# A change to a kernel

A Trainium2 kernel in raw Bass. Each change is traced through the code before it is run; then its result is given, and at the end why.

## The inputs

From the reference program:

~~~python
kernel_name = 'mk_seq_postln_d1_jaxref_r8_4de9b0'
~~~

The reference program's inputs, by name, type and shape:

~~~text
L0_attn_x: float32 [8, 512, 128]
L0_attn_w_qkv: float32 [3072, 128]
L0_attn_w_out: float32 [128, 1024]
L0_attn_b_out: float32 [128]
L0_attn_ln_g: float32 [64]
L0_attn_ln_b: float32 [64]
L0_attn_w1: float32 [16, 64]
L0_attn_b1: float32 [16]
L0_attn_w2: float32 [1, 16]
L0_attn_b2: float32 [1]
L0_ffn_g1: float32 [128]
L0_ffn_Wq: float32 [128, 128]
L0_ffn_Wdkv: float32 [128, 64]
L0_ffn_Wuk: float32 [64, 128]
L0_ffn_Wuv: float32 [64, 128]
L0_ffn_Wo: float32 [128, 128]
L0_ffn_g2: float32 [128]
L0_ffn_gate_w: float32 [128, 8]
L0_ffn_w1: float32 [8, 128, 256]
L0_ffn_w2: float32 [8, 256, 128]
~~~

## The kernel

This version passes the check below. Parts that the changes do not touch are left out, as marked.

~~~python
from contextlib import ExitStack
import numpy as np
import concourse.bass as bass
from concourse import mybir
ALU = mybir.AluOpType
ACT = mybir.ActivationFunctionType
AX = mybir.AxisListType.X
F32 = mybir.dt.float32
F32R = mybir.dt.float32r
BF16 = mybir.dt.bfloat16
NEG_MAX = float(np.finfo(np.float32).min)
ds = bass.ds
B, T, D = 8, 512, 128
P = 128
C = T // P
NC = B * C
H, DH = 16, 64
INNER = H * DH
NI = INNER // P
TOPK = 32
HB = P // TOPK
NH = B // HB
GH = 16
GR0 = 32
LN_EPS = 1e-5
RMS_EPS = 1e-6
MH, MD = 16, 8
LAT = 64
NG = MH // 4
R = 32
SHIFT = 3 * MD
NE, EH = 8, 256
BIG = -1e30
class Chain:
    def __init__(self, eng, sem):
        self.eng, self.sem, self.n, self.base = eng, sem, 0, 0
    def __call__(self, ins):
        self.n += 1
        ins.then_inc(self.sem, 1)
        self.eng.wait_ge(self.sem, self.base + self.n)
def head_at(k):
    return 2 * (k % (H // 2)) + k // (H // 2)
def gated_attention(nc, keep, x, xT, wqkvT, woutT, b_out, ln_g, ln_b, w1gT, b1g, w2gT, b2g):
    X, ident, mhalf, r1 = keep["X"], keep["ident"], keep["mhalf"], keep["r1"]
    ctx = ExitStack()
    with ctx:
        def sb(name, shape, dt=F32):
            return ctx.enter_context(nc.sbuf_tensor(name, shape, dt))
        def sem(name):
            return ctx.enter_context(nc.semaphore(name))
        XT = sb("XT", [P, B * T])
        WQKV = sb("WQKV", [P, 3 * INNER])
        WOUT = sb("WOUT", [P, NI, D])
# ... lines 54 to 86 left out
        GR = sb("GR", [P, NC, 2 * TOPK + 1])
        SR = sb("SR", [P, NH, T])
# ... lines 89 to 91 left out
        QK = sb("QK", [P, 2 * NI, B * TOPK])
        V = sb("V", [P, NH, INNER])
        S0 = sb("S0", [P, H, TOPK])
        mx = sb("mx", [P, 6, H])
        BD = sb("BD", [P, H, P])
        BDT = sb("BDT", [P, H, P])
        OT = sb("OT", [P, NI, P])
# ... lines 99 to 107 left out
        bank = [ctx.enter_context(nc.psum_tensor(f"a{i}", [P, 512], F32)) for i in range(8)]
# ... lines 109 to 208 left out
            def features(j):
                pe.wait_ge(ld_xT[j], 16)
                if j >= 2:
                    pe.wait_ge(f_sb, 2 * (j - 1))
                for k in range(2):
                    b = 2 * j + k
                    last = mm(bank[j % 2][DH * k:DH * k + DH, :], Wc[:, :], XT[:, T * b:T * b + T],
                              start=True, stop=True)
                last.then_inc(f_ps, 1)
# ... lines 218 to 325 left out
        def _(act):
            A = nc.scalar.activation
# ... lines 328 to 368 left out
        def _(dve):
            V_ = nc.vector
# ... lines 371 to 382 left out
            V_.tensor_copy(w2sel[32:64, :, :].rearrange("p j b -> p (j b)")[:, 1:32:10],
                           w2col[32:64, :].broadcast_to([32, 4])).then_inc(wc_ready, 1)
            dve.wait_ge(cb_ps, 1)
            V_.tensor_tensor(cbias[:, :], bank[7][0:64, 0:1], b1col[:, :], ALU.add).then_inc(wc_ready, 1)
            for j in range(B // 2):
                dve.wait_ge(g_ps, j + 1)
                V_.tensor_scalar(var[:, j, :], bank[6 + j % 2][0:64, :], LN_EPS, None, ALU.add).then_inc(g_used, 1)
            dve.wait_ge(std_ready, 1)
            own(V_.reciprocal(var[:, :, :], var[:, :, :]))
            for j in range(B // 2):
                V_.tensor_tensor(hid[:, j, :], bank[2 + j][0:64, :], var[:, j, :], ALU.mult).then_inc(hpre, 1)
            dve.wait_ge(sc_ps, 1)
            ins = V_.tensor_scalar(scores[:, :], bank[0][0:B, :], b2col[:, :], None, ALU.add)
# ... lines 396 to 404 left out
            own(V_.tensor_tensor(pos[:, :], pos[:, :], mask[:, :], ALU.mult))
            V_.tensor_scalar(slot[:, :], pos[:, :], -1.0, None, ALU.add).then_inc(slot_ready, 1)
            dve.wait_ge(slotT_ps, 1)
            V_.tensor_copy(slotT[:, :, :], bank[1][:, 0:B * C].rearrange("p (c b) -> p b c", b=B))
# ... lines 409 to 430 left out
            for i in range(NI // 2):
                dve.wait_ge(qk_ps, i + 1)
                V_.tensor_scalar(QK[:, 2 * i:2 * i + 2, :], bank[i % 4][:, :].rearrange("p (k t) -> p k t", k=2),
                                 DH ** -0.5, None, ALU.mult).then_inc(q_sb, 1)
            dve.wait_ge(vm_ps, 1)
            V_.tensor_copy(vmT[:, :, :], bank[4][:, 0:NI * B].rearrange("p (i b) -> p i b", b=B)).then_inc(vm_sb, 1)
# ... lines 437 to 473 left out
            def normalise(b):
                dve.wait_ge(rstd_ready, b + 1)
                for c in range(C):
                    i = C * b + c
                    last = V_.tensor_scalar(X[:, i, :], y[:, i, :], mv[:, i, 0:1], rs[:, i:i + 1],
                                            ALU.subtract, ALU.mult)
                return last
            for b in range(B):
                dve.wait_ge(at_ps, b + 1)
                dve.wait_ge(xb_ready, b + 1)
                V_.tensor_tensor(y[:, C * b:C * b + C, :], y[:, C * b:C * b + C, :],
                                 bank[b % 4][:, :].rearrange("p (c d) -> p c d", c=C), ALU.add).then_inc(y_ready, 1)
                dve.wait_ge(y_ready, b + 1)
                for c in range(C):
# ... lines 488 to 492 left out
                V_.tensor_scalar(ve[:, C * b:C * b + C], mv[:, C * b:C * b + C, 1], LN_EPS, None,
                                 ALU.add).then_inc(ve_ready, 1)
                if b:
                    normalise(b - 1)
            own(normalise(B - 1))
            own(V_.tensor_tensor(rs[:, :], rs[:, :], rs[:, :], ALU.mult))
            own(V_.tensor_tensor(rs[:, :], rs[:, :], mv[:, :, 1], ALU.mult))
            V_.tensor_scalar(ve[:, :], rs[:, :], RMS_EPS, None, ALU.add).then_inc(ms_ready, 1)
            dve.wait_ge(r1_ready, 1)
SCORE_STEPS, WEIGHT_STEPS = 12, 12
SCORES = ([(c, h, 2) for c in (0, 1) for h in (0, 2)] + [(c, h, 1) for c in (2, 3) for h in range(4)])
WEIGHTS = ([(c, h, 1) for c in (0, 1) for h in range(4)] + [(c, h, 2) for c in (2, 3) for h in (0, 2)])
WEIGHED = [4, 8, 10, 12]
FIRST_UNIT, UNITS_PER_SLOT = 17, 0.74
SPARE = ("turn", "attnT", "project", "tokensT", "logits", "shiftT", "keys", "queries", "nextT", "qkv")
def order_of_trip():
    steps = []
    at = {
        0: [("here", "shift", 1)],
        1: [("here", "keys", 3)],
        2: [("here", "queries", 3), ("here", "place", 3), ("here", "shiftT", 1)],
        3: [("rest", "turn", 0)],
        4: [("rest", "turn", 1)],
        5: [("rest", "turn", 2), ("ahead", "next", 0)],
        6: [("rest", "turn", 3)],
        7: [("ahead", "nextT", 0)],
        8: [("rest", "attnT", 0)],
        9: [("ahead", "qkv", 0)],
        10: [("ahead", "parts", 0), ("rest", "project", 0)],
        11: [("rest", "statistics", 0), ("ahead", "qkv", 1)],
        12: [("here", "shift", 2), ("ahead", "parts", 1)],
        13: [("ahead", "qkv", 2)],
        14: [("rest", "scale", 0), ("here", "shiftT", 2), ("ahead", "parts", 2)],
        15: [("rest", "tokensT", 0)],
        16: [("ahead", "qkv", 3), ("rest", "split", 0)],
        17: [("ahead", "parts", 3), ("rest", "logits", 0)],
        18: [("rest", "rank", 0), ("ahead", "values", 0)],
        19: [("ahead", "keys", 4)],
        20: [("ahead", "queries", 4), ("ahead", "place", 4)],
        21: [("rest", "combine", 0)],
        24: [("here", "shift", 3)],
        25: [("ahead", "keys", 5)],
        26: [("ahead", "queries", 5), ("ahead", "place", 5), ("here", "shiftT", 3)],
        30: [("ahead", "values", 1)],
        36: [("ahead", "shift", 4)],
        37: [("ahead", "keys", 6)],
        38: [("ahead", "queries", 6), ("ahead", "place", 6), ("ahead", "shiftT", 4)],
        42: [("ahead", "values", 2)],
    }
    units = [("hidden", 0)]
    for e in range(NE):
        units += [("hidden", 2 * e + 1)] + [("hidden", 2 * e + 2)] * (e + 1 < NE) + [("down", e)]
    lagging, ending = [], ["norm", "result"]
    def unit():
        if units:
            what = units.pop(0)
            steps.append(("rest",) + what)
            lagging.append([what, 0])
        for item in list(lagging):
            item[1] += 1
            if item[1] == 2:
                steps.append(("rest", {"hidden": "gate", "down": "sum"}[item[0][0]], item[0][1]))
                lagging.remove(item)
        if not units and not lagging and ending:
            steps.append(("rest", ending.pop(0), 0))
# ... lines 558 to 587 left out
def causal_attention_and_experts(nc, keep, g1, Wq, WdkvT, Wuk, Wuv, Wo, g2, gate_w, w1, w2, out):
    X, ident, identb, maskb = keep["X"], keep["ident"], keep["identb"], keep["maskb"]
    qpad, r1, mhalf, tri = keep["qpad"], keep["r1"], keep["mhalf"], keep["tri"]
    ctx = ExitStack()
    with ctx:
        def sb(name, shape, dt=F32):
            return ctx.enter_context(nc.sbuf_tensor(name, shape, dt))
        def sem(name):
            return ctx.enter_context(nc.semaphore(name))
# ... lines 597 to 606 left out
        xrT = sb("xrT", [P, T])
        qs = sb("qs", [P, C, MH, R], F32R)
        ks = sb("ks", [P, C, MH, R], F32R)
        qT = sb("qT", [P, NG, T], F32R)
        kT = sb("kT", [P, NG, T], F32R)
        va = sb("va", [P, C, MH, R])
        negmax = sb("negmax", [P, 2, C, 4])
        shift = sb("shift", [P, C, 4, 2], F32R)
        shiftT = sb("shiftT", [4 * 2, 2, T], F32R)
        prob = sb("prob", [P, 2, 4, T])
        oT = sb("oT", [P, NG, T])
        rden = sb("rden", [P, C, MH])
        attn = sb("attn", [P, C, D])
        attnT = sb("attnT", [P, T])
        x2 = sb("x2", [P, C, D])
        both_x = sb("both_x", [P, C, D])
        t = sb("t", [P, C, D])
        tT = sb("tT", [P, T])
        st2, mv2, ms2, r2 = sb("st2", [P, C, 6]), sb("mv2", [P, C, 2]), sb("ms2", [P, C]), sb("r2", [P, C])
        st3, mv3, ve3, rs3 = sb("st3", [P, C, 6]), sb("mv3", [P, C, 2]), sb("ve3", [P, C]), sb("rs3", [P, C])
        lg, ex = sb("lg", [P, C, NE]), sb("ex", [P, C, NE])
        before, equal = sb("before", [P, C, NE, NE]), sb("equal", [P, C, NE, NE])
        rank, top1 = sb("rank", [P, C, NE]), sb("top1", [P, C])
        wsum, wrec = sb("wsum2", [P, C]), sb("wrec", [P, C])
        comb = sb("comb", [P, C, NE])
        hid = sb("hid2", [P, 2, 2, T])
        tanh = sb("tanh", [P, 2, T])
        vstage = sb("vstage", [P, C, D])
        tTh, tTl = sb("tTh", [P, T], F32R), sb("tTl", [P, T], F32R)
        acc = sb("acc", [P, C, D])
        outb = sb("outb", [P, C, D])
        w1raw = prob[:, 0, :, :].rearrange("p a t -> p (a t)").rearrange("p (e h) -> p e h", e=NE)
        psS = ctx.enter_context(nc.psum_tensor("psS", [P, 2, 512], F32))
        psW = ctx.enter_context(nc.psum_tensor("psW", [P, 2, 512], F32))
        psV = ctx.enter_context(nc.psum_tensor("psV", [P, 512], F32))
        psHid = ctx.enter_context(nc.psum_tensor("psHid", [P, 512], F32))
        psY = ctx.enter_context(nc.psum_tensor("psY", [P, 512], F32))
        spare = ctx.enter_context(nc.psum_tensor("spare", [P, 512], F32))
        names = """ld_w ld_e const w_ps w_ready xr_ready spare_full spare_read v_placed qpad_in s_ps max_ready
            shift_ready shift_in st_ps exp_ready masked pv_done oT_sb both_ready ms2_ready r2_ready t_ready
            tT_split lg_shift lg_exp comb_ready hid_ps tanh_ready hid_ready y_ps y_used ve3_ready rs3_ready
            out_ready out_done own_pool own_dve steps_dve steps_pool""".split()
        s = {n: sem(n) for n in names}
        full = order_of_trip()
        kinds = [[step[1:] for step in full if step[0] in parts] for parts in
                 (("ahead",), ("here", "ahead"), ("here", "rest", "ahead"), ("here", "rest"), ("rest",))]
        uses = [sum(step[0] in SPARE for step in steps) for steps in kinds]
        def run(eng, trip, chain=None, meanwhile=None):
            trip(kinds[0], -1, 0)
            if meanwhile:
                meanwhile()
            trip(kinds[1], 0, uses[0])
            used = uses[0] + uses[1]
            if chain:
                before, chain.n = chain.base + chain.n, 0
            with eng.Fori(1, B - 1) as b:
                if chain:
                    chain.base = before + (b - 1) * OWN_PER_TRIP
                trip(kinds[2], b, used + (b - 1) * uses[2])
            used += (B - 2) * uses[2]
            if chain:
                assert chain.n == OWN_PER_TRIP, chain.n
                chain.base, chain.n = before + (B - 2) * OWN_PER_TRIP, 0
            trip(kinds[3], B - 1, used)
            trip(kinds[4], B, used + uses[3])
        def counter(steps, used):
            place = {step: used + i + 1 for i, step in enumerate(t for t in steps if t[0] in SPARE)}
            return lambda what, n=0: place[what, n]
        def wait(eng, name, count):
            if not isinstance(count, int) or count > 0:
                eng.wait_ge(s[name], count)
# ... lines 678 to 680 left out
        def _(sp):
# ... lines 682 to 691 left out
            def trip(steps, b, used):
                use = counter(steps, used)
                for what, n in steps:
                    if what == "place":
                        sp.wait_ge(s["spare_read"], use("queries", n))
                        wait(sp, "st_ps", WEIGHT_STEPS * (NG * b + n - 3))
                        for a in range(4):
                            rows = slice(R * a, R * a + R)
                            sp.dma_start(qpad[rows, 4 * (n % NG) + a, :].bitcast(F32),
                                         qT[rows, n % NG, :].bitcast(F32)).then_inc(s["qpad_in"], 16)
                    elif what == "shiftT":
                        sp.wait_ge(s["spare_read"], use("shiftT", n))
                        wait(sp, "s_ps", SCORE_STEPS * (NG * b + n + 1))
                        for a in range(4):
                            row = R * a + SHIFT
                            sp.dma_start(qpad[row:row + 2, 4 * (n % NG) + a, :].bitcast(F32),
                                         shiftT[2 * a:2 * a + 2, n % 2, :].bitcast(F32)).then_inc(s["shift_in"], 16)
                    elif what == "result":
                        sp.wait_ge(s["out_ready"], b)
                        sp.dma_start(out_v[:, ds(C * (b - 1), C), :], outb[:, :, :]).then_inc(s["out_done"], 16)
            run(sp, trip)
            sp.wait_ge(s["out_done"], 16 * B + 16)
        @block.gpsimd
        def _(pool):
# ... lines 716 to 719 left out
            own(pool.memset(ks[:, :, :, :].bitcast(F32), 0.0))
            pool.memset(ks[:, :, :, SHIFT:SHIFT + 2].bitcast(F32), 1.0).then_inc(s["const"], 1)
            pool.wait_ge(s["const"], 1)
            def trip(steps, b, used):
                use = counter(steps, used)
                m = b - 1
                for what, n in steps:
                    if what == "values":
                        pool.wait_ge(s["spare_read"], use("qkv", C - 1))
                        wait(pool, "pv_done", NG * C * b + C * n + C)
                        if not isinstance(b, int):
                            pool.sem_inc(s["steps_pool"], 1)
                        for c in range(C):
                            last = pool.tensor_copy(va[:, c, 4 * n:4 * n + 4, 0:MD],
                                                    vstage[:, c, 4 * MD * n:4 * MD * n + 4 * MD].rearrange(
                                                        "p (h m) -> p h m", m=MD))
                        last.then_inc(s["v_placed"], 1)
                    elif what == "statistics":
                        pool.wait_ge(s["ms2_ready"], m + 1)
                        pool.tensor_tensor(r2[:, :], ms2[:, :], mhalf[:, 0:C], ALU.pow).then_inc(s["r2_ready"], 1)
                        pool.wait_ge(s["spare_read"], use("project"))
                        pool.tensor_tensor(both_x[:, :, :], X[:, ds(C * m, C), :], x2[:, :, :],
                                           ALU.add).then_inc(s["both_ready"], 1)
                    elif what == "value":
                        g, kc = divmod(n, C)
                        pool.wait_ge(s["exp_ready"], WEIGHT_STEPS * (NG * b + g) + WEIGHED[kc])
                        if not isinstance(b, int):
                            pool.sem_inc(s["steps_pool"], 1)
                        blk = prob[:, n % 2, :, P * kc:P * kc + P]
                        pool.affine_select(out=blk, in_=blk, compare_op=ALU.is_ge, fill=0.0, base=0,
                                           pattern=[[0, 4], [1, P]], channel_multiplier=-1).then_inc(s["masked"], 1)
                    elif what == "norm":
                        pool.wait_ge(s["ve3_ready"], m + 1)
                        pool.tensor_tensor(rs3[:, :], ve3[:, :], mhalf[:, 0:C], ALU.pow).then_inc(s["rs3_ready"], 1)
            run(pool, trip)
        @block.tensor
        def _(pe):
            mm, tr = nc.tensor.matmul, nc.tensor.transpose
            pe.wait_ge(s["ld_w"], 16 * 6)
            mm(psS[:, 0, 0:2 * D], wd[:, :], wu[:, :, :], start=True, stop=True).then_inc(s["w_ps"], 1)
            pe.wait_ge(s["w_ready"], 1)
            def trip(steps, b, used):
                use = counter(steps, used)
                m = b - 1
                for what, n in steps:
                    if what in SPARE:
                        wait(pe, "spare_read", use(what, n) - 1)
                    if what == "nextT":
                        pe.wait_ge(s["xr_ready"], b + 2)
                        for c in range(C):
                            last = tr(spare[:, P * c:P * c + P], xr[:, c, :], ident[:, :])
                        last.then_inc(s["spare_full"], 1)
                    elif what == "qkv":
                        mm(spare[:, 0:3 * D], xrT[:, P * n:P * n + P], wqkv[:, :], start=True,
                           stop=True).then_inc(s["spare_full"], 1)
                    elif what in ("keys", "queries"):
                        stack = ks if what == "keys" else qs
                        h = 4 * (n % NG)
                        for c in range(C):
                            last = tr(spare[:, P * c:P * c + P],
                                      stack[:, c, h:h + 4, :].rearrange("p h r -> p (h r)").bitcast(F32), ident[:, :])
                        last.then_inc(s["spare_full"], 1)
                    elif what == "turn":
                        if n == 0:
                            pe.wait_ge(s["oT_sb"], NG * m + NG)
                        for g in range(NG):
                            last = tr(spare[:, P * g:P * g + P], oT[:, g, P * n:P * n + P], ident[:, :])
                        last.then_inc(s["spare_full"], 1)
                    elif what == "attnT":
                        for c in range(C):
                            last = tr(spare[:, P * c:P * c + P], attn[:, c, :], ident[:, :])
                        last.then_inc(s["spare_full"], 1)
                    elif what == "project":
                        for c in range(C):
                            last = mm(spare[:, D * c:D * c + D], attnT[:, P * c:P * c + P], wo[:, :], start=True,
                                      stop=True)
                        last.then_inc(s["spare_full"], 1)
                    elif what == "tokensT":
                        pe.wait_ge(s["t_ready"], m + 1)
                        for c in range(C):
                            last = tr(spare[:, P * c:P * c + P], t[:, c, :], ident[:, :])
                        last.then_inc(s["spare_full"], 1)
                    elif what == "logits":
                        for c in range(C):
                            last = mm(spare[:, NE * c:NE * c + NE], tT[:, P * c:P * c + P], wgate[:, :], start=True,
                                      stop=True)
                        last.then_inc(s["spare_full"], 1)
                    elif what == "hidden":
                        e, k = divmod(n, 2)
                        if n == 0:
                            pe.wait_ge(s["tT_split"], m + 1)
                        else:
                            pe.wait_ge(s["hid_ready"], 2 * NE * m + n)
                        for i, (w, v) in enumerate(((w1h, tTh), (w1h, tTl), (w1l, tTh))):
                            last = mm(psHid[:, :], w[:, e, P * k:P * k + P], v[:, :], start=(i == 0), stop=(i == 2))
                        last.then_inc(s["hid_ps"], 1)
                    elif what == "down":
                        pe.wait_ge(s["hid_ready"], 2 * NE * m + 2 * n + 2)
                        if n:
                            pe.wait_ge(s["y_used"], NE * m + n)
                        for c in range(C):
                            for k in range(2):
# ... lines 822 to 824 left out
                    elif what == "score":
# ... lines 826 to 828 left out
                        if i == 0:
                            pe.wait_ge(s["qpad_in"], 64 * (NG * b + u + 1))
                        wait(pe, "max_ready", NG * SCORE_STEPS * b + n - 1)
                        for j in range(heads):
                            dst = psS[:, n % 2, 256 * j:512]
# ... lines 834 to 838 left out
                    elif what == "shiftT":
                        pe.wait_ge(s["shift_ready"], NG * b + n + 1)
                        for c in range(C):
                            last = tr(spare[0:8, P * c:P * c + P],
                                      shift[:, c, :, :].rearrange("p a j -> p (a j)").bitcast(F32), ident[:, :])
                        last.then_inc(s["spare_full"], 1)
                    elif what == "weight":
                        g, i = divmod(n, WEIGHT_STEPS)
                        kc, first, heads = WEIGHTS[i]
                        if i == 0:
                            pe.wait_ge(s["shift_in"], 64 * (NG * b + g + 1))
                        wait(pe, "exp_ready", NG * WEIGHT_STEPS * b + n - 1)
                        q0 = min(P * kc, 256)
                        for j in range(heads):
                            last = mm(psW[:, n % 2, 256 * j:256 * j + T - q0], kT[:, g, P * kc:P * kc + P],
                                      qpad[:, 4 * g + first + j, q0:T], start=True, stop=True)
                        last.then_inc(s["st_ps"], 1)
                    elif what == "value":
                        g, kc = divmod(n, C)
                        pe.wait_ge(s["masked"], NG * C * b + n + 1)
                        if kc == 0:
                            pe.wait_ge(s["v_placed"], NG * b + g + 1)
                            wait(pe, "oT_sb", NG * b + g)
                        for a in range(4):
                            last = mm(psV[R * a:R * a + R, P * kc:T], va[:, kc, 4 * g + a, :],
                                      prob[:, n % 2, a, P * kc:T], start=(kc == 0), stop=(kc == C - 1),
                                      tile_position=(0, R * a))
                        last.then_inc(s["pv_done"], 1)
            run(pe, trip)
        @block.scalar
        def _(act):
            A = nc.scalar.activation
            def trip(steps, b, used):
                use = counter(steps, used)
                m = b - 1
                for what, n in steps:
                    if what in ("nextT", "attnT", "tokensT", "keys", "queries", "shiftT"):
                        act.wait_ge(s["spare_full"], use(what, n))
                    if what == "nextT":
                        A(xrT[:, :], spare[:, :], ACT.Copy).then_inc(s["spare_read"], 1)
                    elif what == "attnT":
                        A(attnT[:, :], spare[:, :], ACT.Copy).then_inc(s["spare_read"], 1)
                    elif what == "keys":
                        wait(act, "st_ps", WEIGHT_STEPS * (NG * b + n - 3))
                        A(kT[:, n % NG, :], spare[:, :], ACT.Copy).then_inc(s["spare_read"], 1)
                    elif what == "queries":
                        wait(act, "qpad_in", 64 * (NG * b + n - 3))
                        A(qT[:, n % NG, :], spare[:, :], ACT.Copy).then_inc(s["spare_read"], 1)
                    elif what == "shiftT":
                        wait(act, "shift_in", 64 * (NG * b + n - 1))
                        A(shiftT[:, n % 2, :], spare[0:8, :], ACT.Copy).then_inc(s["spare_read"], 1)
                    elif what == "tokensT":
                        A(tTh[:, :], spare[:, :], ACT.Copy)
                        A(tT[:, :], spare[:, :], ACT.Copy).then_inc(s["spare_read"], 1)
                    elif what == "combine":
                        act.wait_ge(s["lg_shift"], m + 1)
                        A(ex[:, :, :], lg[:, :, :], ACT.Exp).then_inc(s["lg_exp"], 1)
                    elif what == "hidden":
                        act.wait_ge(s["hid_ps"], 2 * NE * m + n + 1)
                        A(tanh[:, n % 2, :], psHid[:, :], ACT.Tanh, scale=0.5).then_inc(s["tanh_ready"], 1)
                    elif what == "heads":
                        act.wait_ge(s["pv_done"], NG * C * b + C * n + C)
                        if n == 0 and ("turn", 0) in steps:
                            act.wait_ge(s["spare_full"], use("turn", C - 1))
                        A(oT[:, n, :], psV[:, :], ACT.Copy).then_inc(s["oT_sb"], 1)
                    elif what == "weight":
                        g, i = divmod(n, WEIGHT_STEPS)
                        kc, first, heads = WEIGHTS[i]
                        if n == 0 and isinstance(b, int) and b == 0:
                            act.wait_ge(s["w_ready"], 2)
                        if first == 0:
                            wait(act, "pv_done", NG * C * b + C * g + kc - 1)
                        act.wait_ge(s["st_ps"], NG * WEIGHT_STEPS * b + n + 1)
                        skip = P * kc - min(P * kc, 256)
                        width = T - P * kc
                        src = psW[:, n % 2, :].rearrange("p (j t) -> p j t", j=heads)[:, :, skip:skip + width]
                        A(prob[:, kc % 2, first:first + heads, P * kc:T], src, ACT.Exp).then_inc(s["exp_ready"], 1)
            run(act, trip)
        @block.vector
        def _(dve):
            V = nc.vector
            own = Chain(dve, s["own_dve"])
            def trip(steps, b, used):
                use = counter(steps, used)
                m = b - 1
                for what, n in steps:
                    if what == "next":
                        for c in range(C):
                            last = V.tensor_scalar(xr[:, c, :], X[:, ds(C * (b + 1) + c, 1), :],
                                                   r1[:, ds(C * (b + 1) + c, 1)], None, ALU.mult)
                        last.then_inc(s["xr_ready"], 1)
                    elif what == "parts":
                        dve.wait_ge(s["spare_full"], use("qkv", n))
                        if n == 0:
                            wait(dve, "v_placed", NG * (b + 1))
                        q, k = (spare[:, D * i:D * i + D].rearrange("p (h m) -> p h m", m=MD) for i in range(2))
                        V.tensor_copy(qs[:, n, :, 0:MD], q)
                        own(V.tensor_copy(ks[:, n, :, 0:MD], k))
                        V.tensor_copy(vstage[:, n, :], spare[:, 2 * D:3 * D])
                        V.tensor_copy(qs[:, n, :, MD:2 * MD], qs[:, n, :, 0:MD].bitcast(F32))
                        V.tensor_copy(ks[:, n, :, 2 * MD:3 * MD], ks[:, n, :, 0:MD].bitcast(F32))
                        V.tensor_tensor(qs[:, n, :, 2 * MD:3 * MD], q, qs[:, n, :, 0:MD].bitcast(F32), ALU.subtract)
                        V.tensor_tensor(ks[:, n, :, MD:2 * MD], k, ks[:, n, :, 0:MD].bitcast(F32),
                                        ALU.subtract).then_inc(s["spare_read"], 1)
                    elif what == "maximum":
                        u, i = divmod(n, SCORE_STEPS)
                        c, first, heads = SCORES[i]
                        dve.wait_ge(s["s_ps"], NG * SCORE_STEPS * b + n + 1)
                        src = psS[:, n % 2, :].rearrange("p (j t) -> p j t", j=heads)[:, :, 0:P * (c + 1)]
                        V.tensor_reduce(negmax[:, u % 2, c, first:first + heads], src, AX, ALU.max,
                                        negate=True).then_inc(s["max_ready"], 1)
                    elif what == "shift":
                        dve.wait_ge(s["max_ready"], SCORE_STEPS * (NG * b + n + 1))
                        own(V.tensor_copy(shift[:, :, :, 0], negmax[:, n % 2, :, :]))
                        V.tensor_tensor(shift[:, :, :, 1], negmax[:, n % 2, :, :], shift[:, :, :, 0].bitcast(F32),
                                        ALU.subtract).then_inc(s["shift_ready"], 1)
                    elif what == "turn":
                        dve.wait_ge(s["spare_full"], use("turn", n))
                        src = spare[:, :].rearrange("p (h r) -> p h r", r=R)
                        own(V.reciprocal(rden[:, n, :], src[:, :, MD]))
                        V.tensor_tensor(attn[:, n, :].rearrange("p (h m) -> p h m", m=MD), src[:, :, 0:MD],
                                        rden[:, n, :].unsqueeze(2).broadcast_to([P, MH, MD]),
                                        ALU.mult).then_inc(s["spare_read"], 1)
                    elif what == "statistics":
                        dve.wait_ge(s["spare_full"], use("project"))
                        V.tensor_tensor(x2[:, :, :], X[:, ds(C * m, C), :],
                                        spare[:, :].rearrange("p (c d) -> p c d", d=D),
                                        ALU.add).then_inc(s["spare_read"], 1)
                        dve.wait_ge(s["spare_read"], use("project"))
                        for c in range(C):
                            last = V.bn_stats(st2[:, c, :], x2[:, c, :])
# ... lines 970 to 975 left out
                        V.scalar_tensor_tensor(out=ms2[:, :], in0=ms2[:, :], scalar=RMS_EPS, in1=mv2[:, :, 1],
                                               op0=ALU.add, op1=ALU.add).then_inc(s["ms2_ready"], 1)
                    elif what == "scale":
                        dve.wait_ge(s["r2_ready"], m + 1)
                        for c in range(C):
                            last = V.tensor_scalar(t[:, c, :], x2[:, c, :], r2[:, c:c + 1], None, ALU.mult)
                        last.then_inc(s["t_ready"], 1)
                    elif what == "split":
                        dve.wait_ge(s["spare_read"], use("tokensT"))
                        V.tensor_tensor(tTl[:, :], tT[:, :], tTh[:, :].bitcast(F32),
                                        ALU.subtract).then_inc(s["tT_split"], 1)
                    elif what == "rank":
                        dve.wait_ge(s["spare_full"], use("logits"))
                        V.tensor_copy(lg[:, :, :], spare[:, 0:C * NE].rearrange("p (c e) -> p c e", e=NE)
                                      ).then_inc(s["spare_read"], 1)
                        dve.wait_ge(s["spare_read"], use("logits"))
                        other = lg[:, :, :].unsqueeze(2).broadcast_to([P, C, NE, NE])
                        this = lg[:, :, :].unsqueeze(3).broadcast_to([P, C, NE, NE])
# ... lines 994 to 1002 left out
                    elif what == "combine":
# ... lines 1004 to 1006 left out
                        own(V.tensor_reduce(wsum[:, :], rank[:, :, :], AX, ALU.add))
                        own(V.reciprocal(wrec[:, :], wsum[:, :]))
                        V.tensor_tensor(comb[:, :, :], rank[:, :, :],
                                        wrec[:, :].unsqueeze(2).broadcast_to([P, C, NE]),
                                        ALU.mult).then_inc(s["comb_ready"], 1)
                    elif what == "gate":
                        e, k = divmod(n, 2)
                        dve.wait_ge(s["tanh_ready"], 2 * NE * m + n + 1)
                        if e >= 2 and k == 0:
                            dve.wait_ge(s["y_ps"], NE * m + e - 1)
                        V.scalar_tensor_tensor(out=hid[:, e % 2, k, :], in0=tanh[:, n % 2, :], scalar=1.0,
                                               in1=psHid[:, :], op0=ALU.add, op1=ALU.mult).then_inc(s["hid_ready"], 1)
                    elif what == "sum":
                        if n == 0:
                            dve.wait_ge(s["comb_ready"], m + 1)
                            dve.wait_ge(s["both_ready"], m + 1)
                        else:
                            dve.wait_ge(s["y_used"], NE * m + n)
                        dve.wait_ge(s["y_ps"], NE * m + n + 1)
                        for c in range(C):
                            last = V.scalar_tensor_tensor(out=acc[:, c, :], in0=psY[:, D * c:D * c + D],
                                                          scalar=comb[:, c, n:n + 1],
                                                          in1=(acc if n else both_x)[:, c, :], op0=ALU.mult,
                                                          op1=ALU.add)
                        last.then_inc(s["y_used"], 1)
                    elif what == "norm":
                        dve.wait_ge(s["y_used"], NE * m + NE)
                        for c in range(C):
                            last = V.bn_stats(st3[:, c, :], acc[:, c, :])
                        own(last)
                        dve.sem_inc(s["steps_dve"], 1)
                        for c in range(C):
                            last = V.bn_aggr(mv3[:, c, :], st3[:, c, :])
                        own(last)
                        V.tensor_scalar(ve3[:, :], mv3[:, :, 1], LN_EPS, None, ALU.add).then_inc(s["ve3_ready"], 1)
                    elif what == "result":
                        dve.wait_ge(s["rs3_ready"], m + 1)
                        dve.wait_ge(s["out_done"], 16 * m + 16)
                        for c in range(C):
                            last = V.tensor_scalar(outb[:, c, :], acc[:, c, :], mv3[:, c, 0:1], rs3[:, c:c + 1],
                                                   ALU.subtract, ALU.mult)
                        last.then_inc(s["out_ready"], 1)
            dve.wait_ge(s["w_ps"], 1)
            V.tensor_scalar(wqkv[:, D:3 * D], psS[:, 0, 0:2 * D], g1c[:, :], None, ALU.mult)
            V.tensor_scalar(wqkv[:, 0:D], wqkv[:, 0:D], g1c[:, :], MD ** -0.5, ALU.mult,
                            ALU.mult).then_inc(s["w_ready"], 1)
            dve.wait_ge(s["const"], 1)
            def expert_weights():
                dve.wait_ge(s["ld_e"], 64)
                V.tensor_scalar(w1raw, w1raw, g2c[:, :], None, ALU.mult)
                V.tensor_scalar(wexp2[:, :, :, :], wexp2[:, :, :, :], 0.5, None, ALU.mult)
                V.memset(outb[:, 0, 0:1], 0.0).then_inc(s["out_done"], 16)
                own(V.tensor_scalar(wgate[:, :], wgate[:, :], g2c[:, :], None, ALU.mult))
                own(V.tensor_copy(w1h[:, :, :], w1raw))
                V.tensor_tensor(w1l[:, :, :], w1raw, w1h[:, :, :].bitcast(F32), ALU.subtract).then_inc(s["w_ready"], 1)
            run(dve, trip, own, expert_weights)
OWN_PER_TRIP = 24
PER_TRIP = 0
INPUTS = ["x", "xT", "wqkvT", "woutT", "b_out", "ln_g", "ln_b", "w1gT", "b1g", "w2gT", "b2g"]
INPUTS2 = ["g1", "Wq", "WdkvT", "Wuk", "Wuv", "Wo", "g2", "gate_w", "w1", "w2"]
def program(nc, ins, out):
    with ExitStack() as ctx:
        def sb(name, shape, dt=F32):
            return ctx.enter_context(nc.sbuf_tensor(name, shape, dt))
        keep = {
            "X": sb("X", [P, NC, D]),
            "qpad": sb("qpad", [P, MH, T], F32R),
            "ident": sb("ident", [P, P]),
            "identb": sb("identb", [P, P], BF16),
            "maskb": sb("maskb", [P, P], BF16),
            "tri": sb("tri", [P, NE, NE]),
            "r1": sb("r1", [P, NC]),
# ... lines 1079 to 1082 left out
def kernel(**inputs):
# ... lines 1084 to 1112 left out
    for name, v in laid.items():
        arrays[f"in_{name}"] = v = np.ascontiguousarray(v)
        ins[name] = nc.dram_tensor(f"in_{name}", v.shape, mybir.dt.from_np(v.dtype), kind="ExternalInput").ap()
    out = nc.dram_tensor("out", tokens.shape, F32, kind="ExternalOutput").ap()
# ... lines 1117 to 1120 left out
~~~

## The check

Each version is built for the chip and then run in the instruction-level simulator with its race detector on. The run must end, and the outputs must be finite and agree with the reference within bounds. A version can fail by a data race, a semaphore race, a deadlock, NaN or inf, wrong values, a read of memory that it has not written, or a refusal by the build. The simulator fills memory that was never written with NaN and refuses most reads of bytes that still belong to an earlier tile.

## Change 1, to the kernel above

~~~diff
--- before.py
+++ after.py
@@ -619,7 +619,7 @@
         attn = sb("attn", [P, C, D])
         attnT = sb("attnT", [P, T])
         x2 = sb("x2", [P, C, D])
-        both_x = sb("both_x", [P, C, D])
+        prod = sb("prod", [P, 2, C, D])
         t = sb("t", [P, C, D])
         tT = sb("tT", [P, T])
         st2, mv2, ms2, r2 = sb("st2", [P, C, 6]), sb("mv2", [P, C, 2]), sb("ms2", [P, C]), sb("r2", [P, C])
@@ -643,7 +643,7 @@
         psY = ctx.enter_context(nc.psum_tensor("psY", [P, 512], F32))
         spare = ctx.enter_context(nc.psum_tensor("spare", [P, 512], F32))
         names = """ld_w ld_e const w_ps w_ready xr_ready spare_full spare_read v_placed qpad_in s_ps max_ready
-            shift_ready shift_in st_ps exp_ready masked pv_done oT_sb both_ready ms2_ready r2_ready t_ready
+            shift_ready shift_in st_ps exp_ready masked pv_done oT_sb high_ready prod_ready prod_used both_ready ms2_ready r2_ready t_ready
             tT_split lg_shift lg_exp comb_ready hid_ps tanh_ready hid_ready y_ps y_used ve3_ready rs3_ready
             out_ready out_done own_pool own_dve steps_dve steps_pool""".split()
         s = {n: sem(n) for n in names}
@@ -738,7 +738,8 @@
                         pool.wait_ge(s["ms2_ready"], m + 1)
                         pool.tensor_tensor(r2[:, :], ms2[:, :], mhalf[:, 0:C], ALU.pow).then_inc(s["r2_ready"], 1)
                         pool.wait_ge(s["spare_read"], use("project"))
-                        pool.tensor_tensor(both_x[:, :, :], X[:, ds(C * m, C), :], x2[:, :, :],
+                        wait(pool, "out_ready", m)
+                        pool.tensor_tensor(acc[:, :, :], X[:, ds(C * m, C), :], x2[:, :, :],
                                            ALU.add).then_inc(s["both_ready"], 1)
                     elif what == "value":
                         g, kc = divmod(n, C)
@@ -748,6 +749,11 @@
                         blk = prob[:, n % 2, :, P * kc:P * kc + P]
                         pool.affine_select(out=blk, in_=blk, compare_op=ALU.is_ge, fill=0.0, base=0,
                                            pattern=[[0, 4], [1, P]], channel_multiplier=-1).then_inc(s["masked"], 1)
+                    elif what == "sum":
+                        pool.wait_ge(s["both_ready"] if n == 0 else s["prod_used"], m + 1 if n == 0 else NE * m + n)
+                        pool.wait_ge(s["y_used"], NE * m + n + 1)
+                        pool.tensor_tensor(acc[:, :, :], acc[:, :, :], prod[:, n % 2, :, :],
+                                           ALU.add).then_inc(s["prod_used"], 1)
                     elif what == "norm":
                         pool.wait_ge(s["ve3_ready"], m + 1)
                         pool.tensor_tensor(rs3[:, :], ve3[:, :], mhalf[:, 0:C], ALU.pow).then_inc(s["rs3_ready"], 1)
@@ -876,6 +882,15 @@
                         act.wait_ge(s["spare_full"], use(what, n))
                     if what == "nextT":
                         A(xrT[:, :], spare[:, :], ACT.Copy).then_inc(s["spare_read"], 1)
+                    elif what == "parts":
+                        act.wait_ge(s["spare_full"], use("qkv", n))
+                        q, k = (spare[:, D * i:D * i + D].rearrange("p (h m) -> p h m", m=MD).unsqueeze(
+                            2).broadcast_to([P, MH, 2, MD]) for i in range(2))
+                        A(qs[:, n, :, 0:2 * MD].rearrange("p h (j m) -> p h j m", j=2), q, ACT.Copy)
+                        A(ks[:, n, :, :].rearrange("p h (j m) -> p h j m", j=2)[:, :, :, 0:MD], k, ACT.Copy)
+                        if n == 0:
+                            wait(act, "v_placed", NG * (b + 1))
+                        A(vstage[:, n, :], spare[:, 2 * D:3 * D], ACT.Copy).then_inc(s["high_ready"], 1)
                     elif what == "attnT":
                         A(attnT[:, :], spare[:, :], ACT.Copy).then_inc(s["spare_read"], 1)
                     elif what == "keys":
@@ -928,15 +943,8 @@
                                                    r1[:, ds(C * (b + 1) + c, 1)], None, ALU.mult)
                         last.then_inc(s["xr_ready"], 1)
                     elif what == "parts":
-                        dve.wait_ge(s["spare_full"], use("qkv", n))
-                        if n == 0:
-                            wait(dve, "v_placed", NG * (b + 1))
+                        dve.wait_ge(s["high_ready"], C * (b + 1) + n + 1)
                         q, k = (spare[:, D * i:D * i + D].rearrange("p (h m) -> p h m", m=MD) for i in range(2))
-                        V.tensor_copy(qs[:, n, :, 0:MD], q)
-                        own(V.tensor_copy(ks[:, n, :, 0:MD], k))
-                        V.tensor_copy(vstage[:, n, :], spare[:, 2 * D:3 * D])
-                        V.tensor_copy(qs[:, n, :, MD:2 * MD], qs[:, n, :, 0:MD].bitcast(F32))
-                        V.tensor_copy(ks[:, n, :, 2 * MD:3 * MD], ks[:, n, :, 0:MD].bitcast(F32))
                         V.tensor_tensor(qs[:, n, :, 2 * MD:3 * MD], q, qs[:, n, :, 0:MD].bitcast(F32), ALU.subtract)
                         V.tensor_tensor(ks[:, n, :, MD:2 * MD], k, ks[:, n, :, 0:MD].bitcast(F32),
                                         ALU.subtract).then_inc(s["spare_read"], 1)
@@ -1019,18 +1027,13 @@
                     elif what == "sum":
                         if n == 0:
                             dve.wait_ge(s["comb_ready"], m + 1)
-                            dve.wait_ge(s["both_ready"], m + 1)
-                        else:
-                            dve.wait_ge(s["y_used"], NE * m + n)
+                        if n >= 2:
+                            dve.wait_ge(s["prod_used"], NE * m + n - 1)
                         dve.wait_ge(s["y_ps"], NE * m + n + 1)
-                        for c in range(C):
-                            last = V.scalar_tensor_tensor(out=acc[:, c, :], in0=psY[:, D * c:D * c + D],
-                                                          scalar=comb[:, c, n:n + 1],
-                                                          in1=(acc if n else both_x)[:, c, :], op0=ALU.mult,
-                                                          op1=ALU.add)
-                        last.then_inc(s["y_used"], 1)
+                        V.tensor_tensor(prod[:, n % 2, :, :], psY[:, :].rearrange("p (c d) -> p c d", d=D),
+                                        comb[:, :, n:n + 1].broadcast_to([P, C, D]), ALU.mult).then_inc(s["y_used"], 1)
                     elif what == "norm":
-                        dve.wait_ge(s["y_used"], NE * m + NE)
+                        dve.wait_ge(s["prod_used"], NE * m + NE)
                         for c in range(C):
                             last = V.bn_stats(st3[:, c, :], acc[:, c, :])
                         own(last)
@@ -1060,7 +1063,7 @@
                 own(V.tensor_copy(w1h[:, :, :], w1raw))
                 V.tensor_tensor(w1l[:, :, :], w1raw, w1h[:, :, :].bitcast(F32), ALU.subtract).then_inc(s["w_ready"], 1)
             run(dve, trip, own, expert_weights)
-OWN_PER_TRIP = 24
+OWN_PER_TRIP = 20
 PER_TRIP = 0
 INPUTS = ["x", "xT", "wqkvT", "woutT", "b_out", "ln_g", "ln_b", "w1gT", "b1g", "w2gT", "b2g"]
 INPUTS2 = ["g1", "Wq", "WdkvT", "Wuk", "Wuv", "Wo", "g2", "gate_w", "w1", "w2"]
~~~

### Trace

1. The diff, hunk by hunk.
 - `both_x` (2 KiB per partition) is replaced by `prod` [P, 2, C, D] (4 KiB).
 - Semaphores `high_ready`, `prod_ready` and `prod_used` are added.
 - Pool "statistics" writes X + x2 into `acc`, after `wait(pool, "out_ready", m)`.
 - Pool gains "sum": `acc += prod[:, n % 2]`, which increments `prod_used`.
 - ACT gains "parts": it copies the high halves into `qs` and `ks` plus `vstage` out of `spare`, and increments `high_ready`.
 - DVE "parts" loses three waits (`spare_full`, `v_placed`, one `own`) and five copies, and waits `high_ready`.
 - DVE "sum" becomes one multiply from `psY` into `prod`. Its `both_ready` and `y_used` waits go, and a `prod_used` wait comes.
 - DVE "norm" waits `prod_used`.
 - `OWN_PER_TRIP` goes from 24 to 20.

2. Space and names. Growth is 2 KiB. The printed tensors of this phase plus the visible weights come to about 190 KiB against roughly 208 KiB usable; the total cannot be formed exactly. No printed line still names `both_x`. `prod_ready` is created and never used, which does no harm.

3. Chain count. The assertion is `chain.n == OWN_PER_TRIP`. Trip kind 2 has "parts" 0..3, each formerly holding one `own(V.tensor_copy(ks...))`. Removing four gives 24 - 4 = 20. "sum" held no `own`. The count agrees.

4. ACT operands. Is the shape right? `qs[:, n, :, 0:16]` becomes [P, 16, 2, 8]. The source `spare[:, 128*i:...]` becomes [P, 16, 8], unsqueezed to [P, 16, 1, 8] and broadcast to [P, 16, 2, 8]. For `ks`, R = 32 splits into j = 2 by m = 16, and `0:MD` selects columns 0–7 and 16–23. The old code put high at `qs` 0–7 and 8–15 and at `ks` 0–7 and 16–23, the same places. DVE still writes low at `qs` 16–23 and `ks` 8–15. Columns 24–25 stay constant or untouched. ACT may read PSUM and write SBUF, and ACT already writes F32R tensors such as `kT`. The low half subtracts whatever high half was stored, so the split remains consistent.

5. Does ACT overwrite `ks` before Pool's initial memsets? ACT has no `const` wait. In trip -1 it waits `spare_full` for qkv 0. PE issues that after nextT, which waits `xr_ready` >= 1. DVE's "next" raises that only after `dve.wait_ge(s["const"], 1)`, before `run`. Pool raises `const` on its last printed memset, with the zeroing passed through `own`. The chain Pool, DVE, PE, ACT orders it.

6. `qs` and `ks` against PE reads of the previous contents. In trip b the last such reads are keys 3 (slot 1) and queries 3 (slot 2); qkv 0 is at slot 9. The Trainium skill's TensorE page says matmuls complete in program order, so `spare_full` for qkv 0 covers the transposes. Closed for n = 0..3.

7. Counts for `high_ready`: four per trip holding "ahead", trips -1 to 6. DVE waits `C*(b+1)+n+1`. Trip -1 gives 1..4, trip 0 gives 5..8, trip 6 gives 29..32. These match the increments. The increment sits on the third ACT copy. ScalarE is a strict FIFO, and the kernel uses the same shape at `A(tTh...)` before `A(tT...).then_inc`, where DVE reads `tTh`; that precedent alone is not proof, but the three copies pass through one pipeline in order.

8. Can ACT and DVE touch bank `spare` together, or PE overwrite it early? DVE begins after ACT's third copy has finished. The only `spare_read` increment for qkv is on DVE's last subtract. PE's next spare use waits `use(what, n) - 1`. No overlap, and one increment per use remains.

9. `vstage`. Pool reads it in "values". ACT waits `v_placed` >= `NG*(b+1)` before the n = 0 write: 0 in trip -1 (skipped), 4 in trip 0, 28 in trip 6. Each earlier trip placed four groups, if "values" 3 lies in the left-out part of `order_of_trip`; the old DVE wait used the same number. Writes n = 1..3 follow on ACT. Pool's read waits `spare_read` for qkv 3, which DVE raises after `high_ready`. Closed.

10. Could moving that wait to ACT hang? All engines walk one step list. `v_placed` at trip b's slot 10 needs "values" of trip b-1, whose PE, ACT and Pool predecessors are steps of earlier trips. ACT has already issued them. DVE waits ACT within the same step, and ACT waits PE's earlier qkv step. No backward edge appears.

11. `acc` start. Pool overwrites `acc` for batch m after `out_ready` >= m. DVE increments that on the final "result" tensor_scalar of batch m-1, the last reader of `acc`. Values: m = 0 skips or waits 0, m = 3 waits 3, m = 7 waits 7. "result" ends the previous trip, so it is met. `x2` and `X` are read after `spare_read` for "project", raised by DVE's write of `x2`.

12. `acc` accumulation. The Trainium skill says consecutive Pool instructions are no barrier between cores. Sum 0 waits `both_ready` m+1; sum n waits `prod_used` 8m+n, Pool's own previous sum. For m = 3, n = 5: 29, meaning 24 earlier plus sums 0..4. Each also waits `y_used` 8m+n+1, the DVE multiply of that n. Both inputs are SBUF fp32, legal on Pool.

13. `prod` reuse. DVE n >= 2 waits `prod_used` 8m+n-1: sums 0..n-2 complete, the reader of that slot. At n = 7 it is 8m+6, so sum 5 has freed slot 1. But n = 0 and n = 1 of the next batch have no wait. Do they race with sums 6 and 7? DVE's "norm" of the previous batch waits 8(m-1)+8 and precedes them on DVE. That is ordered.

14. Removed waits with other jobs. `both_ready` on DVE protected `x2` from the next "statistics" write; now "norm" waits sum 7, which follows sum 0, which waited `both_ready`. `y_used` on DVE ordered `acc` against itself, no longer written there. The `spare_full` wait that also protected `xr` survives through `high_ready`.

15. `psY`. PE's "down" n waits `y_used` 8m+n. For n = 0 it waits `hid_ready`, raised by a DVE gate after the previous "norm", hence after sum 7's multiply. The multiply has one PSUM input; `comb[:, :, n:n+1]` broadcasts [P, C, 1] to [P, C, D], matching.

16. Order of the tail: "sum" is appended two units after "down", and "norm" only when `lagging` is empty, so Pool's sum 7 precedes "norm" on both engines. DVE sum n needs Pool sum n-2, an earlier step. No cycle. The arithmetic is still x + x2 + the eight weighted terms in order, with a separately rounded product.

17. Weighing. The riskiest access is DVE's unguarded `prod` write at n = 0, closed by `dve.wait_ge(s["prod_used"], NE * m + NE)` in "norm"; next is ACT's first `ks` write, closed through `const` and `xr_ready`. The left-out parts of `order_of_trip` and the purpose of `steps_pool` leave some doubt. The forecast is a pass.

Verdict before the run: it passes the check (chance of passing: 84 in 100).

### Result

The version deadlocked.

~~~text
DeadlockException: Deadlock detected!
simulate(): machine quiescent with 18 timeline(s) still parked — deadlock:
  core 0 I-1174: parked on SemWait { wait: SyncWait { sync_type: semaphore, id: 177, ant_name: Some("exp_ready"), wait_mode: sem_ge_imm, wait_value: Some(16), wait_reg: None }, receive_overhead_ns: 35 }
  core 0 I-1808: parked on SemWait { wait: SyncWait { sync_type: semaphore, id: 169, ant_name: Some("spare_read"), wait_mode: sem_ge_imm, wait_value: Some(19), wait_reg: None }, receive_overhead_ns: 12 }
  core 0 I-3870: parked on SemWait { wait: SyncWait { sync_type: semaphore, id: 168, ant_name: Some("spare_full"), wait_mode: sem_ge_imm, wait_value: Some(20), wait_reg: None }, receive_overhead_ns: 4 }
  core 0 I-4791: parked on SemWait { wait: SyncWait { sync_type: semaphore, id: 181, ant_name: Some("high_ready"), wait_mode: sem_ge_imm, wait_value: Some(7), wait_reg: None }, receive_overhead_ns: 7 }
[cut]
~~~

## Trying a fix

The cut message shows 4 of 18 parked timelines. DVE waits `high_ready` >= 7: "parts" 2 of trip 0, 4 * 1 + 2 + 1. Trip -1 has 12 spare uses, so in trip 0 qkv 2 is use 19 and "shiftT" 2 use 20. ACT waits `spare_full` >= 20 and PE `spare_read` >= 19, both at "shiftT" 2. Slot 14 lists "shiftT" 2 before "parts" 2. The added ACT "parts" branch therefore comes after a wait for a transpose that PE issues only once DVE "parts" 2 has freed `spare`, and DVE waits for ACT. Pool's `exp_ready` 16 follows from stalled ACT. ACT must serve use 19 before use 20. Reordering slot 14 does so and keeps the copies on ACT. The other printed "parts" entries precede later ACT spare readers.

~~~diff
--- before.py
+++ after.py
@@ -523,5 +523,5 @@
         12: [("here", "shift", 2), ("ahead", "parts", 1)],
         13: [("ahead", "qkv", 2)],
-        14: [("rest", "scale", 0), ("here", "shiftT", 2), ("ahead", "parts", 2)],
+        14: [("rest", "scale", 0), ("ahead", "parts", 2), ("here", "shiftT", 2)],
         15: [("rest", "tokensT", 0)],
         16: [("ahead", "qkv", 3), ("rest", "split", 0)],
~~~

ACT now copies out use 19, DVE subtracts and raises `spare_read` to 19, and PE can issue use 20. "parts" is not in `SPARE`, so no count moves, and no printed branch of PE, DVE or SP handles both swapped steps. Trip -1 has no "shiftT" 2 and already ran. The remaining risk is a fault hidden until now in the Pool "sum" chain or the left-out part of `order_of_trip`; its printed counts agree, so a pass is likely. Chance of passing: 88 in 100.

The patched version passed the check.

The run confirms the reordering: the check ends with right values, so the check finds no second fault and the Pool "sum" chain holds there. The patched version was not run on a chip. The patch cures the fault and keeps the whole change, adding no wait. On ACT the `shiftT` 2 copy now queues behind the three "parts" 2 copies. Placing "parts" 2 in slot 13, right after `qkv` 2, would serve as well by the code.

## Why change 1 failed

Every engine walks one shared step list in order, so a wait placed before a step on one engine must not depend on that step. The rule comes from the code. In the earlier passing kernel ACT had no "parts" branch, and DVE has no "shiftT" branch, so DVE released the bank alone. The Trainium skill's debugging page names unsatisfiable semaphore waits as a hang cause, so a chip would hang too (not run).

The trace in hindsight. Step 10 went wrong: "ACT waits PE's earlier qkv step. No backward edge appears." It did not ask whether ACT needs the spare bank again between `qkv` n and "parts" n, and never walked slots 13 and 14, which are printed.

Step 8 quoted PE's wait on `use(what, n) - 1` but used it only to rule out an overlap. Applied to "shiftT" 2, it demands an increment that now depends on a later ACT step. Numbering the spare uses of trip 0 would have shown this.

Step 16 checked list order only for the tail. It also says that "sum" is appended two units after "down"; a new item's count reaches 1 in its own unit and 2 in the next, so it is one unit, which does not change the order claimed. Step 17 put the doubt on left-out lines although the deciding entries are printed. The counts in steps 3 and 7 hold.

To carry over. When part of a bank's release moves to another engine that walks the same step list, list every step of that engine between the bank's fill and the moved step, and check that none waits for a later use of the same bank or for anything else that needs the bank's release.
